# A change to a kernel

A Trainium2 kernel in raw Bass. Each change is traced through the code before it is run; then its result is given, and at the end why.

## The inputs

From the reference program:

~~~python
kernel_name = 'mk_xattn_ffn_d1_seqx_r8_200a4c'
~~~

The reference program's inputs, by name, type and shape:

~~~text
x: float32 [4, 256, 128]
ctx_1024: float32 [4, 256, 128]
L0_ffn_gate_w: float32 [128, 8]
L0_ffn_gate_b: float32 [8]
L0_ffn_w1: float32 [8, 128, 512]
L0_ffn_w3: float32 [8, 128, 512]
L0_ffn_w2: float32 [8, 512, 128]
~~~

## The kernel

This version passes the check below. Parts that the changes do not touch are left out, as marked.

~~~python
from contextlib import ExitStack
import numpy as np
import concourse.bass as bass
from concourse import mybir
P = 128
BATCH, SEQ, D = 4, 256, 128
HEADS, HEAD_DIM = 16, 8
EXPERTS, FFN, TOP_K = 8, 512, 2
EPS = 1e-5
TILES = BATCH * SEQ // P
TPB = SEQ // P
GROUPS = HEADS // 4
ROWS = 32
QK_COLS = 3 * HEAD_DIM
MAX_COL = QK_COLS + 4
# ... lines 16 to 19 left out
SCORE_COLS = SEQ + P
FT = FFN // P
TOKENS = BATCH * SEQ
SLOTS = P
SLOT_TILES = TOP_K * TOKENS // SLOTS + EXPERTS - 1
SEEN = TOKENS - SEQ
EARLY = -(-(TOP_K * SEEN - EXPERTS * (SLOTS - 1)) // SLOTS)
LATER = SLOT_TILES - EARLY
PAD_TILES = SLOT_TILES - TOP_K * TOKENS // SLOTS
PADS = EXPERTS + PAD_TILES
SLOT_ROWS = EXPERTS * TOKENS + PAD_TILES * SLOTS
WEIGHT_COL, TARGET_COL = D, D + 1
# ... lines 32 to 38 stand in the diff
        bits = np.ascontiguousarray(a, np.float32).view(np.uint32).astype(np.uint64)
        return ((bits + 0x800) & 0xFFFFF000).astype(np.uint32).view(np.float32)
    slope = np.cumprod(np.full(HEADS, 2.0 ** (-8.0 / HEADS), np.float32), dtype=np.float32)
    token = np.arange(SEQ, dtype=np.float32).reshape(TPB, P).T[:, :, None]
    q = np.zeros((P, TPB, HEADS, 8), np.float32)
    k = np.zeros((P, TPB, HEADS, 8), np.float32)
# ... lines 45 to 49 left out
    p = np.arange(P)
    fold = (p[:, None] % VHIGH == np.arange(VHIGH)) & (p[:, None] < VROWS)
    return np.concatenate([np.eye(P), np.where(p[None, :] > p[:, None], -1e30, 0.0),
                           np.where(p[:, None] > p[None, :], -1e30, 0.0),
                           q.reshape(P, -1), k.reshape(P, -1), fold], 1).astype(np.float32)
# ... lines 55 to 61 stand in the diff
    shared = np.concatenate([first_slot, full.reshape(-1), begun.reshape(-1),
                             up_to.reshape(-1), np.arange(LATER)]).astype(np.float32)
    targets = (p[:, None, None] * TILES * TOP_K + np.arange(TILES)[None, :, None] * TOP_K
               + np.arange(TOP_K)[None, None, :]).astype(np.int32).view(np.float32)
    unused = TOKENS * TOP_K + p[:, None] * PADS + np.arange(PADS)[None, :]
    unused = unused.astype(np.int32).view(np.float32)
    return np.concatenate([before, np.broadcast_to(shared, (P, shared.size)),
                           targets.reshape(P, -1), unused], 1)
def build(nc, x, ctx_in, gate_w, gate_b, w2, up_w, consts, route, out, slots, results):
# ... lines 71 to 74 left out
    with ExitStack() as stack:
        def sb(name, shape, dt=F32):
            return stack.enter_context(nc.sbuf_tensor(name, shape, dt))
        def sem(name):
            return stack.enter_context(nc.semaphore(name))
# ... lines 80 to 87 left out
        x_in = tokens[:, 0].rearrange("p (t d) -> p t d", d=D)
        x_norm = tokens[:, 1].rearrange("p (t d) -> p t d", d=D)
# ... lines 90 to 100 left out
        stats = sb("stats", [P, TILES * 2])
        veps = sb("veps", [P, TILES])
        power = sb("power", [P, TILES])
        rstd = sb("rstd", [P, TILES])
        qk_t = sb("qk_t", [P, GROUPS, 2, SEQ], F32R)
# ... lines 106 to 111 stand in the diff
        p_high = [[sb(f"p_high{i}{h}", [P, 2, SCORE_COLS], F32R) for h in range(2)]
                  for i in range(2)]
        p_low = [[sb(f"p_low{i}{h}", [P, 2, SCORE_COLS], F32R) for h in range(2)]
                 for i in range(2)]
        o_t = sb("o_t", [VROWS, GROUPS, SEQ])
        r_den = sb("r_den", [P, TPB, HALF])
        attn = sb("attn", [P, TPB, HALF, HEAD_DIM])
        x_mid = sb("x_mid", [P, TILES, D])
        pads = sb("pads", [P, PADS, ROW])
        xm = sb("xm", [P, TILES, TOP_K, ROW])
        xt = sb("xt", [P, TOKENS])
        logits = sb("logits", [P, TILES, EXPERTS])
        top = sb("top", [P, TILES, 8])
        rest = sb("rest", [P, TILES, EXPERTS])
        before_b = sb("before_b", [P, P], BF16)
        ones_b = sb("ones_b", [P, P], BF16)
        chosen = sb("chosen", [P, TILES, EXPERTS], BF16)
        best = sb("best", [P, TILES, 8])
# ... lines 130 to 137 stand in the diff
        both_places = sb("both_places", [P, TILES])
        place_i = sb("place_i", [P, TILES, TOP_K], I32)
# ... lines 140 to 159 left out
        banks = stack.enter_context(nc.psum_tensor("banks", [P, 8, 512], F32))
# ... lines 161 to 163 left out
        misc = banks[:, 7]
# ... lines 165 to 168 left out
        at = P
        first_slot = rc[:, at:at + EXPERTS]
# ... lines 171 to 175 left out
        at += LATER
        targets = rc[:, at:at + TILES * TOP_K].rearrange("p (t k) -> p t k", k=TOP_K)
        unused = rc[:, at + TILES * TOP_K:]
        def round_logits(r):
            lo, hi = ROUNDS[r]
# ... lines 181 to 187 stand in the diff
        first_s1 = ((s1, banks[:, 5:7]), (banks[:, 2:4], s1), (banks[:, 5:7], s1))
        by_sums = pv[:, SEQ:SEQ + TPB * VROWS].rearrange("p (t c) -> p t c", t=TPB)
        in_misc = misc[:, 0:TPB * VROWS].rearrange("p (t c) -> p t c", t=TPB)
        def diagonal(bank):
            return bank.rearrange("p (a b) -> p a b", b=SEQ)[:, :, 0:P]
# ... lines 193 to 202 left out
        pads_in = sem("pads_in")
# ... lines 204 to 206 left out
        y_in = [sem(f"y_in{i}") for i in range(TILES // TPB)]
        out_sem = sem("out_sem")
        dve_chain = sem("dve_chain")
# ... lines 210 to 230 left out
        x_norm_ready = sem("x_norm_ready")
        x_copied = sem("x_copied")
        x_turned = sem("x_turned")
        x_kept = sem("x_kept")
        logits_done = sem("logits_done")
        logits_kept = sem("logits_kept")
        logits_shifted = sem("logits_shifted")
        gate_exp = sem("gate_exp")
        chosen_ready = sem("chosen_ready")
        ranked = sem("ranked")
        ranks_kept = sem("ranks_kept")
        placed = sem("placed")
# ... lines 243 to 259 left out
        LAST = BATCH - 1
        @block.sync
        def _(sp):
            tiled = lambda a: a.rearrange("(n p) d -> p n d", p=P)
            sp.dma_start(x_in[:, 0:TPB], tiled(x)[:, 0:TPB]).then_inc(first_in, 16)
            sp.dma_start(k_in[:], tiled(ctx_in)[:, 0:TPB]).then_inc(k_loaded, 16)
            sp.dma_start(v_in[:], tiled(ctx_in)[:, 0:TPB]).then_inc(v_loaded, 16)
            sp.dma_start(x_in[:, TPB:], tiled(x)[:, TPB:]).then_inc(rest_in, 16)
            sp.dma_start(gate_sb[:], gate_w).then_inc(gate_in, 16)
            sp.dma_start(bias_sb[:], gate_b.partition_broadcast(P)).then_inc(gate_in, 16)
            def load_keys(b):
                sp.wait_ge(k_nat_ready, b)
                sp.dma_start(k_in[:], tiled(ctx_in)[:, ds(TPB * b, TPB)]).then_inc(k_loaded, 16)
            def load_values(b):
                sp.wait_ge(v_ready[0], b)
                sp.wait_ge(v_ready[1], b)
                sp.dma_start(v_in[:], tiled(ctx_in)[:, ds(TPB * b, TPB)]).then_inc(v_loaded, 16)
            sp.dma_start(rc[:], route).then_inc(route_in, 16)
            def fill_pads(experts):
                for e in experts:
                    sp.dma_start(slots[e * TOKENS:(e + 1) * TOKENS, :]
# ... lines 281 to 286 stand in the diff
            fill_pads(range(EXPERTS // 2))
            load_keys(2)
            fill_pads(range(EXPERTS // 2, EXPERTS))
            sp.dma_start(slots[EXPERTS * TOKENS:, :].rearrange("(n p) c -> p n c", p=P),
# ... lines 291 to 301 stand in the diff
                                          max_val=SLOT_ROWS - SLOTS)
                    sp.dma_start(xs[:, t, :], slots[ds(first, SLOTS), :]).then_inc(xs_in[t], 16)
            def load_up(t):
                if t >= UP_BUFFERS:
                    sp.wait_ge(up_done, t - UP_BUFFERS + 1)
                first = sp.value_load(tile_weights[0:1, t:t + 1], min_val=0,
                                      max_val=(EXPERTS - 1) * UP_ROWS)
                sp.dma_start(w_up[t % UP_BUFFERS][:], up_w[ds(first, UP_ROWS), :]
# ... lines 310 to 319 stand in the diff
            load_slots(range(EARLY, EARLY + 3))
            for t in range(EARLY + 1, SLOT_TILES):
                load_up(t)
# ... lines 323 to 326 left out
            sp.wait_ge(y_out, 16 * SLOT_TILES)
            for i, ts in enumerate(pieces):
                sp.dma_start(y_all[:, ts], parts[:, ts]).then_inc(y_in[i], 16)
            for i, ts in enumerate(pieces):
                sp.wait_ge(y_summed, i + 1)
                sp.dma_start(tiled(out)[:, ts], y_sum[:, ts]).then_inc(out_sem, 16)
            sp.wait_ge(out_sem, 16 * len(pieces))
        @block.tensor
        def _(pe):
            for s in (*pv_done, *pv_turned):
                pe.sem_inc(s, 1)
            def stack_group(g, bank):
                for nat, at in ((q_nat, 0), (k_nat, SEQ)):
                    for t in range(TPB):
                        src = nat[:, t * HEADS + 4 * g:t * HEADS + 4 * g + 4, :]
# ... lines 342 to 393 left out
            def turn_values(grp, to):
                for t in range(TPB):
                    for i in range(2):
                        last = nc.tensor.matmul(to[:, t, i * VHIGH:(i + 1) * VHIGH],
# ... lines 398 to 407 stand in the diff
                lo, hi = ROUNDS[r]
                for t in range(lo, hi):
                    last = nc.tensor.matmul(round_logits(r)[:, t - lo, :],
                                            xt[:, t * P:(t + 1) * P], gate_sb[:],
                                            start=True, stop=True, skip_group_check=True)
                last.then_inc(logits_done, 1)
            def rank(r):
                lo, hi = ROUNDS[r]
                ranks = round_ranks(r)
                nc.tensor.matmul(ranks[:, 0:hi - lo, :].rearrange("p t e -> p (t e)"), before_b[:],
                                 chosen[:, lo:hi].rearrange("p t e -> p (t e)"),
                                 start=True, stop=False, skip_group_check=True)
                for t in range(lo, hi):
                    last = nc.tensor.matmul(
                        ranks[:, t + 1 - lo:, :], ones_b[:],
                        chosen[:, t, :].unsqueeze(1).broadcast_to([P, hi - t, EXPERTS]),
                        start=False, stop=t == hi - 1, skip_group_check=True)
                last.then_inc(ranked, 1)
# ... lines 426 to 447 left out
            pe.wait_ge(stack_kept, GROUPS)
# ... lines 449 to 465 left out
            def sequence(b, last_one):
                for g in range(GROUPS):
                    n = 4 * b + g
                    more = [not last_one or g + ahead < GROUPS for ahead in range(4)]
                    if more[1]:
                        pe.wait_ge(q_max_ready, n + 2)
# ... lines 472 to 479 stand in the diff
                    if more[1] and not more[3]:
# ... lines 481 to 488 stand in the diff
                        scores_for_maxima((g + 3) % GROUPS, 0)
                    pe.wait_ge(pv_kept, after(n))
                    if g == 0:
                        pe.wait_ge(attn_done[1], after(b))
                    if g == 2 and not last_one:
                        pe.wait_ge(attn_done[0], after(b + 1))
                    if last_one and g == 2:
                        pe.wait_ge(q_max_ready, GROUPS * BATCH)
# ... lines 497 to 501 left out
                    if more[3] and g % 2:
                        pe.wait_ge(max_done[1], n + 3)
                        pe.wait_ge(stack_kept, n + 4)
                        scores_for_maxima((g + 3) % GROUPS, 0)
# ... lines 506 to 518 stand in the diff
                        scores_for_exp((g + 1) % GROUPS, 1)
                    pe.wait_ge(low_done[1], n + 1)
                    values(g, 1)
                    if more[3]:
                        pe.wait_ge(max_done[0], n + 4)
# ... lines 524 to 544 stand in the diff
                    pe.wait_ge(xst_done, t)
                nc.tensor.transpose(xs_ps, xs[:, t, 0:D], ident).then_inc(xs_turned, 1)
# ... lines 547 to 570 left out
            for b in range(LAST):
                sequence(b, False)
            sequence(LAST, True)
# ... lines 574 to 596 stand in the diff
                up(t)
            down(EARLY - 2)
            keep_clock(10)
# ... lines 600 to 606 stand in the diff
                    up(t)
                if t + 1 < SLOT_TILES:
                    turn_slots(t + 1)
                if t > EARLY:
                    down(t - 1)
        @block.scalar
        def _(act):
# ... lines 614 to 627 left out
            def exponentials(g, half, n):
# ... lines 629 to 632 left out
                src = s2[half][:, :, 0:SCORE_COLS]
# ... lines 634 to 645 left out
            def sequence(b, last_one):
                for g in range(GROUPS):
# ... lines 648 to 650 left out
                    elif g % 2 and not last_one:
                        exponentials(g + 1, 0, n + 1)
                        keep_sums(g, b, n)
                        keep_stack(g, misc, n + GROUPS + 1)
                        exponentials(g + 1, 1, n + 1)
                    else:
# ... lines 657 to 672 stand in the diff
                nc.scalar.activation(xt[:, lo * P:hi * P], misc[:, 0:(hi - lo) * P],
                                     ACT.Copy).then_inc(x_kept, 1)
            def copy_x(b):
# ... lines 676 to 682 stand in the diff
                nc.scalar.activation(ratio[:, lo:hi], ratio[:, lo:hi], ACT.Exp)\
                    .then_inc(gate_exp, 1)
# ... lines 685 to 694 left out
            for b in range(LAST):
                sequence(b, False)
            sequence(LAST, True)
            keep_slots(0)
# ... lines 699 to 708 stand in the diff
                silu_gate(t)
            keep_slots(EARLY)
            for t in range(EARLY, SLOT_TILES):
# ... lines 712 to 715 left out
        def _(pool):
            pool_steps = [0]
            def link(ins):
                pool_steps[0] += 1
                ins.then_inc(pool_chain, 1)
                pool.wait_ge(pool_chain, pool_steps[0])
# ... lines 722 to 724 left out
            def low_keys():
                nc.gpsimd.tensor_tensor(k_rows[:, :, 1, :].bitcast(F32R), k_src,
                                        k_rows[:, :, 0, :], ALU.subtract).then_inc(k_nat_ready, 1)
# ... lines 728 to 741 left out
            def value_columns(b, grp):
                pool.wait_ge(v_loaded, 16 * b + 16)
                for low in (False, True):
                    for t in range(TPB):
                        for i, dst in enumerate(parts(t, grp, low)):
                            at = (2 * grp + i) * 4 * HEAD_DIM
                            src = v_in[:, t, at:at + 4 * HEAD_DIM]\
# ... lines 749 to 765 left out
            def inverse_root(tiles, count):
                pool.wait_ge(var_ready, count)
                nc.gpsimd.tensor_tensor(rstd[:, tiles], veps[:, tiles], power[:, tiles], ALU.pow)\
                    .then_inc(rstd_ready, 1)
# ... lines 770 to 788 left out
            def scatter(t):
                for k in range(TOP_K):
                    nc.gpsimd.indirect_dma_start(
                        out=slots, out_offset=bass.IndirectOffsetOnAxis(place_i[:, t, k:k + 1], 0),
                        in_=xm[:, t, k, :], in_offset=None)\
                        .then_inc(slots_out[t * P // SEEN], 16)
# ... lines 795 to 826 stand in the diff
                nc.gpsimd.indirect_dma_start(
                    out=results, out_offset=bass.IndirectOffsetOnAxis(
# ... lines 829 to 831 left out
        def _(dve):
# ... lines 833 to 835 left out
            def link(ins):
                steps[0] += 1
                ins.then_inc(dve_chain, 1)
                dve.wait_ge(dve_chain, steps[0])
            var = stats[:].rearrange("p (t c) -> p t c", c=2)[:, :, 1]
            def tile_sums(src, tiles):
                for t in tiles:
                    last = nc.vector.bn_stats(bn[:, t, :], src[:, t, :])
                link(last)
            def moments(tiles, scale):
                for t in tiles:
                    last = nc.vector.bn_aggr(stats[:, 2 * t:2 * t + 2], bn[:, t, :])
                link(last)
# ... lines 849 to 855 stand in the diff
            dve.wait_ge(const_in, 16)
            nc.vector.tensor_copy(q_nat[:, :, QK_COLS:ROWS], q_const)
            nc.vector.tensor_copy(cb[:].rearrange("p a n -> p (a n)"), cf[:, 0:3 * P])\
                .then_inc(masks_ready, 1)
# ... lines 860 to 876 stand in the diff
                if half == 0 and not (isinstance(count, int) and count == 1):
                    dve.wait_ge(max_split, count - 1)
                dve.wait_ge(s1_done[half], count)
                hs = slice(2 * half, 2 * half + 2)
                nc.vector.tensor_reduce(neg_max[:, 0, hs], s1[:, :, 0:P], AX.X, ALU.max,
                                        negate=True)
                return nc.vector.tensor_reduce(neg_max[:, 1, hs], s1[:, :, P:P + SEQ], AX.X,
                                               ALU.max, negate=True).then_inc(max_done[half], 1)
            def split_maxima(count):
                if not (isinstance(count, int) and count == 1):
# ... lines 887 to 893 stand in the diff
            def place_maxima(g, count):
                dve.wait_ge(max_turned, count)
                dve.wait_ge(stack_kept, count)
                nc.vector.tensor_tensor(q_max_t[:, g, :], misc[:, 0:SEQ],
                                        qk_t[:, g, 0, :].bitcast(F32), ALU.add)\
# ... lines 899 to 933 left out
            link(x_normalised(range(7, TILES)))
# ... lines 935 to 943 stand in the diff
                dve.wait_ge(gate_in, 32)
                nc.vector.tensor_copy(before_b[:], rc[:, 0:P])
                nc.vector.memset(picks[:], 0.0)
                nc.vector.memset(best[:], NEVER)
                link(nc.vector.tensor_copy(xm[:, :, :, TARGET_COL].bitcast(I32),
# ... lines 949 to 952 left out
            def wide(r):
                lo, hi = ROUNDS[r]
                return slice(lo, hi), [P, hi - lo, EXPERTS]
            def keep_logits(r):
                ts, shape = wide(r)
                dve.wait_ge(logits_done, r + 1)
                nc.vector.tensor_tensor(logits[:, ts], round_logits(r),
                                        bias_sb[:].unsqueeze(1).broadcast_to(shape), ALU.add)\
                    .then_inc(logits_kept, 1)
            def choose(r):
                ts, shape = wide(r)
                lo, hi = ROUNDS[r]
                dve.wait_ge(logits_kept, r + 1)
# ... lines 966 to 972 stand in the diff
                for t in range(lo, hi):
# ... lines 974 to 999 stand in the diff
                                        ALU.add).then_inc(ranks_kept, 1)
                dve.wait_ge(ranks_kept, r + 1)
                nc.vector.tensor_tensor(own_place[:, ts], place[:, r, 0:hi - lo], chosen[:, ts],
                                        ALU.mult)
                link(nc.vector.tensor_tensor(at_best[:, ts], place[:, r, 0:hi - lo],
# ... lines 1005 to 1014 stand in the diff
                link(nc.vector.tensor_tensor(over[:], up_to,
                                             n_each[:].unsqueeze(1).broadcast_to(square), ALU.mult))
                link(nc.vector.tensor_reduce(n_up_to[:], over[:], AX.X, ALU.add))
                link(nc.vector.tensor_tensor(
                    passed[:, 0:count], n_up_to[:].unsqueeze(1).broadcast_to(shape),
# ... lines 1020 to 1022 left out
                nc.vector.tensor_scalar(tile_weights[:, first:first + count],
                                        tile_expert[:, 0:count], float(EXPERTS - 1), float(FFN),
                                        ALU.min, ALU.mult).then_inc(table_ready, 1)
                link(nc.vector.tensor_tensor(passed[:, 0:count], passed[:, 0:count],
                                             step[:].unsqueeze(1).broadcast_to(shape), ALU.mult))
                link(nc.vector.tensor_reduce(tile_first[:, 0:count], passed[:, 0:count], AX.X,
                                             ALU.add))
                nc.vector.scalar_tensor_tensor(tile_row[:, first:first + count],
                                               tile_first[:, 0:count], float(SLOTS),
# ... lines 1032 to 1038 stand in the diff
                link(nc.vector.tensor_reduce(n_tiles[:], over[:], AX.X, ALU.add))
                link(nc.vector.tensor_scalar(step[:], n_tiles[:], -1.0, float(EXPERTS), ALU.mult,
                                             ALU.add))
                list_tiles(n_tiles, 0, EARLY, 1)
                dve.wait_ge(rows_ready, 1)
                link(nc.vector.tensor_tensor(n_left[:], n_tiles[:], n_up_to[:], ALU.subtract))
                link(nc.vector.tensor_scalar(n_left[:], n_left[:], float(EARLY), 0.0, ALU.add,
                                             ALU.max))
                link(nc.vector.tensor_tensor(picks[:, 0:EXPERTS], n_left[:], n_tiles[:], ALU.min))
                nc.vector.tensor_scalar(first_row[:], tile_no, picks[:, 0:1], float(SLOTS),
                                        ALU.add, ALU.mult)
# ... lines 1050 to 1056 stand in the diff
                link(nc.vector.tensor_tensor(n_left[:], n_tiles[:], picks[:, 0:EXPERTS],
# ... lines 1058 to 1087 stand in the diff
                        finish_heads(b, g // 2, by_sums)
                        last = add_residual(b, g // 2)
                    if last_one and g >= 2:
                        finish_heads(b, g - 2, in_misc)
# ... lines 1092 to 1109 stand in the diff
                if t >= 2:
                    dve.wait_ge(down_done, t - 1)
                nc.vector.tensor_tensor(hid[t % 2][:], silu[t % 2][:], u_ps[t % 2], ALU.mult)\
                    .then_inc(mul_done, 1)
            def result(t):
                dve.wait_ge(down_done, t + 1)
                nc.vector.tensor_scalar(y[:, t, :], y_ps, xs[:, t, WEIGHT_COL:WEIGHT_COL + 1],
                                        None, ALU.mult).then_inc(y_done, 1)
            for b in range(BATCH):
# ... lines 1119 to 1137 stand in the diff
                if t > EARLY:
                    result(t - 1)
            for i in range(TILES // TPB):
                ts = slice(i * TPB, (i + 1) * TPB)
# ... lines 1142 to 1168 left out
~~~

## The check

Each version is built for the chip and then run in the instruction-level simulator with its race detector on. The run must end, and the outputs must be finite and agree with the reference within bounds. A version can fail by a data race, a semaphore race, a deadlock, NaN or inf, wrong values, a read of memory that it has not written, or a refusal by the build. The simulator fills memory that was never written with NaN and refuses most reads of bytes that still belong to an earlier tile.

## Change 1, to the kernel above

~~~diff
--- before.py
+++ after.py
@@ -32,7 +32,7 @@
 ROW = D + 2
 UP_BUFFERS = 6
 UP_ROWS = D * 2 * FFN // SEQ
-ROUNDS = ((0, 4), (4, 6), (6, 8))
+ROUNDS = tuple((TPB * b, TPB * (b + 1)) for b in range(BATCH))
 NEVER = 3e38
 def constants():
     def high(a):
@@ -55,7 +55,7 @@
 def routing_constants():
     p = np.arange(P)
     before = (p[:, None] < p[None, :]).astype(np.float32)
-    first_slot = np.arange(EXPERTS) * TOKENS + 1
+    first_slot = np.arange(EXPERTS) * TOKENS
     full = first_slot[:, None] + (np.arange(EXPERTS)[None, :] + 1) * SLOTS
     begun = first_slot[:, None] + np.arange(EXPERTS)[None, :] * SLOTS
     up_to = np.arange(EXPERTS)[:, None] >= np.arange(EXPERTS)[None, :]
@@ -106,6 +106,7 @@
         q_max_t = sb("q_max_t", [P, GROUPS, SEQ], F32R)
         neg_max = sb("neg_max", [P, TPB, 4])
         max_nat = sb("max_nat", [P, TPB, 4, ROWS])
+        nothing = sb("nothing", [P, 1])
         zeros = sb("zeros", [P, TPB * D])
         v_pad = sb("v_pad", [P, TPB * HEADS * VROWS + VROWS], F32R)
         probs = [sb(f"probs{i}", [P, 2, SCORE_COLS]) for i in range(2)]
@@ -130,8 +131,9 @@
         others = sb("others", [P, TILES, EXPERTS])
         is_best = sb("is_best", [P, TILES, EXPERTS])
         ratio = sb("ratio", [P, TILES])
-        share = sb("share", [P, TILES])
-        place = sb("place", [P, len(ROUNDS), TILES + 1, EXPERTS])
+        bottom = sb("bottom", [P, TILES])
+        limits = sb("limits", [P, 3])
+        place = sb("place", [P, len(ROUNDS), TPB + 1, EXPERTS])
         own_place = sb("own_place", [P, TILES, EXPERTS])
         best_place = sb("best_place", [P, TILES])
         at_best = sb("at_best", [P, TILES, EXPERTS])
@@ -181,7 +183,7 @@
             return misc[:, SEQ:SEQ + (hi - lo) * EXPERTS].rearrange("p (t e) -> p t e", e=EXPERTS)
         def round_ranks(r):
             lo, hi = ROUNDS[r]
-            bank = banks[:, 0] if r == 1 else misc
+            bank = banks[:, 0] if r == BATCH - 2 else misc
             return bank[:, SEQ:SEQ + (hi - lo + 1) * EXPERTS]\
                 .rearrange("p (t e) -> p t e", e=EXPERTS)
         k_rows = k_nat[:, :, 0:QK_COLS].rearrange("p n (r c) -> p n r c", c=HEAD_DIM)
@@ -281,6 +283,10 @@
                                  .rearrange("(n p) c -> p n c", p=P),
                                  pads[:, e:e + 1].broadcast_to([P, TOKENS // SLOTS, ROW]))\
                         .then_inc(pads_in, 16)
+            def copy_x(b):
+                sp.wait_ge(x_norm_ready, b + 1)
+                ts = slice(TPB * b, TPB * (b + 1))
+                sp.dma_start(xm[:, ts, 1, 0:D], xm[:, ts, 0, 0:D]).then_inc(x_copied, 16)
             load_keys(1)
             load_values(1)
             sp.wait_ge(pads_ready, 1)
@@ -291,11 +297,14 @@
                          pads[:, EXPERTS:]).then_inc(pads_in, 16)
             load_values(2)
             load_keys(3)
+            copy_x(0)
             load_values(3)
             for e in range(EXPERTS):
                 sp.dma_start(w_down[:, e * FFN:(e + 1) * FFN].rearrange("p (j d) -> p j d", d=D),
                              w2.rearrange("(n p) d -> p n d", p=P)[:, e * FT:(e + 1) * FT])\
                     .then_inc(w_in, 16)
+            copy_x(1)
+            copy_x(2)
             def load_slots(tiles):
                 for t in tiles:
                     first = sp.value_load(tile_row[0:1, t:t + 1], min_val=0,
@@ -310,10 +319,12 @@
                              .rearrange("(p a) c -> p (a c)", p=P))\
                     .then_inc(up_in[t % UP_BUFFERS], 16)
             sp.wait_ge(rows_ready, 1)
-            for t in range(EARLY):
+            for t in range(2):
                 load_up(t)
             sp.wait_ge(slots_out[0], 16 * TOP_K * SEEN // P)
             load_slots(range(EARLY))
+            for t in range(2, EARLY):
+                load_up(t)
             sp.wait_ge(rows_ready, 2)
             load_up(EARLY)
             sp.wait_ge(slots_out[1], 16 * TOP_K * SEQ // P)
@@ -398,10 +409,10 @@
                                                 o_t[:, 2 * grp + i, t * P:(t + 1) * P], fold,
                                                 start=True, stop=True)
                 last.then_inc(pv_turned[grp], 1)
-            def turn_x(r):
+            def turn_x(r, at=0):
                 lo, hi = ROUNDS[r]
                 for t in range(lo, hi):
-                    last = nc.tensor.transpose(misc[:, (t - lo) * P:(t - lo + 1) * P],
+                    last = nc.tensor.transpose(misc[:, at + (t - lo) * P:at + (t - lo + 1) * P],
                                                xm[:, t, 0, 0:D], ident)
                 last.then_inc(x_turned, 1)
             def gate(r):
@@ -472,8 +483,6 @@
                         pe.wait_ge(exp_done[0], after(n + 1))
                         scores_for_exp((g + 1) % GROUPS, 0)
                     if not last_one and g == 1:
-                        if b == LAST - 1:
-                            pe.wait_ge(x_kept, 1)
                         pe.wait_ge(q_nat_ready, b + 2)
                         pe.wait_ge(k_nat_ready, b + 2)
                         stack_group(0, misc)
@@ -481,8 +490,8 @@
                         pe.wait_ge(exp_done[1], after(n + 1))
                         scores_for_exp((g + 1) % GROUPS, 1)
                     if last_one and g == 1:
-                        pe.wait_ge(x_kept, 2)
-                        gate(1)
+                        pe.wait_ge(x_kept, LAST)
+                        gate(LAST - 1)
                     if more[3] and g % 2 == 0:
                         pe.wait_ge(max_done[1], n + 3)
                         pe.wait_ge(stack_kept, n + 4)
@@ -506,13 +515,16 @@
                     if more[2]:
                         pe.wait_ge(max_split, n + 3)
                         pe.wait_ge(stack_kept, GROUPS * BATCH if last_one else n + 4)
-                        if b == LAST - 1 and g == 1:
-                            gate(0)
                         if last_one and g == 1:
-                            pe.wait_ge(logits_kept, 2)
-                        if b == LAST - 1 and g == 3:
-                            pe.wait_ge(chosen_ready, 1)
-                            rank(0)
+                            pe.wait_ge(logits_kept, LAST)
+                        if 0 < b < LAST and g == 1:
+                            pe.wait_ge(x_norm_ready, b)
+                            turn_x(b - 1, SEQ)
+                        if 0 < b < LAST and g == 2:
+                            gate(b - 1)
+                        if 0 < b < LAST and g == 3:
+                            pe.wait_ge(chosen_ready, b)
+                            rank(b - 1)
                         turn_max()
                     if more[1] and more[3]:
                         pe.wait_ge(exp_done[1], after(n + 1))
@@ -524,21 +536,23 @@
                         scores_for_maxima((g + 3) % GROUPS, 1)
                     if not last_one and g:
                         pe.wait_ge(q_max_ready, n + 3)
-                        if b == LAST - 1 and g == 1:
-                            pe.wait_ge(logits_kept, 1)
-                        if b == LAST - 1 and g == 3:
-                            pe.wait_ge(ranks_kept, 1)
+                        if b and g == 1:
+                            pe.wait_ge(x_kept, b)
+                        if b and g == 2:
+                            pe.wait_ge(logits_kept, b)
+                        if b and g == 3:
+                            pe.wait_ge(ranks_kept, b)
                         stack_group(g, misc)
                     if g % 2 and not last_one:
                         pe.wait_ge(pv_kept, after(n + 1))
                         turn_values(g // 2, by_sums)
                     if last_one and g == 1:
-                        pe.wait_ge(chosen_ready, 2)
-                        rank(1)
-                    if b >= LAST - 1 and g == 0:
+                        pe.wait_ge(chosen_ready, LAST)
+                        rank(LAST - 1)
+                    if last_one and g == 0:
                         pe.wait_ge(q_max_ready, n + 3)
-                        pe.wait_ge(x_norm_ready, b)
-                        turn_x(b - (LAST - 1))
+                        pe.wait_ge(x_norm_ready, LAST)
+                        turn_x(LAST - 1)
             def turn_slots(t):
                 pe.wait_ge(xs_in[t], 16)
                 if t:
@@ -574,23 +588,23 @@
             pe.wait_ge(pv_kept, after(GROUPS * BATCH))
             turn_values(1, in_misc)
             keep_clock(30)
-            pe.wait_ge(ranks_kept, 2)
+            pe.wait_ge(ranks_kept, LAST)
             turn_slots(0)
             pe.wait_ge(table_ready, 1)
             up(0)
             turn_slots(1)
             up(1)
             pe.wait_ge(x_norm_ready, BATCH)
-            turn_x(2)
+            turn_x(LAST)
             turn_slots(2)
             pe.wait_ge(w_in, 16 * EXPERTS)
             down(0)
-            pe.wait_ge(x_kept, 3)
-            gate(2)
+            pe.wait_ge(x_kept, BATCH)
+            gate(LAST)
             up(2)
-            pe.wait_ge(chosen_ready, 3)
-            pe.wait_ge(logits_kept, 3)
-            rank(2)
+            pe.wait_ge(chosen_ready, BATCH)
+            pe.wait_ge(logits_kept, BATCH)
+            rank(LAST)
             for t in range(3, EARLY):
                 turn_slots(t)
                 down(t - 2)
@@ -600,7 +614,7 @@
             down(EARLY - 1)
             keep_clock(20)
             pe.wait_ge(table_ready, 2)
-            pe.wait_ge(ranks_kept, 3)
+            pe.wait_ge(ranks_kept, BATCH)
             turn_slots(EARLY)
             for t in range(EARLY, SLOT_TILES + 1):
                 if t < SLOT_TILES:
@@ -657,16 +671,14 @@
                         exponentials(g + 1, 0, n + 1)
                         exponentials(g + 1, 1, n + 1)
                         keep_sums(g, b, n)
-                    if b >= LAST - 1 and g == 0:
-                        keep_x(b - (LAST - 1))
+                    if last_one and g == 0:
+                        keep_x(LAST - 1)
                     if not last_one and g % 2 == 0:
                         keep_stack(g, misc, n + GROUPS + 1)
-                    if b and g == 1:
-                        copy_x(b - 1)
-                    if b == LAST - 1 and g == 2:
-                        gate_exponentials(0)
+                    if 0 < b < LAST and g == 3:
+                        gate_exponentials(b - 1)
                     if last_one and g == 1:
-                        gate_exponentials(1)
+                        gate_exponentials(LAST - 1)
             def keep_x(r):
                 act.wait_ge(x_turned, r + 1)
                 lo, hi = ROUNDS[r]
@@ -676,7 +688,7 @@
                 act.wait_ge(x_norm_ready, b + 1)
                 ts = slice(TPB * b, TPB * (b + 1))
                 nc.scalar.activation(xm[:, ts, 1, 0:D], xm[:, ts, 0, 0:D], ACT.Copy)\
-                    .then_inc(x_copied, 1)
+                    .then_inc(x_copied, 16)
             def gate_exponentials(r):
                 lo, hi = ROUNDS[r]
                 act.wait_ge(logits_shifted, r + 1)
@@ -699,10 +711,10 @@
             silu_gate(0)
             keep_slots(1)
             silu_gate(1)
-            keep_x(2)
+            keep_x(LAST)
             copy_x(LAST)
             keep_slots(2)
-            gate_exponentials(2)
+            gate_exponentials(LAST)
             silu_gate(2)
             for t in range(3, EARLY):
                 keep_slots(t)
@@ -795,32 +807,37 @@
             def places_given(r):
                 pool.wait_ge(placed, r + 1)
                 pool.wait_ge(payload_ready, r + 1)
-                pool.wait_ge(x_copied, ROUNDS[r][1] // TPB)
+                pool.wait_ge(x_copied, 16 * (r + 1))
             def sequence(b):
                 for g in range(GROUPS):
                     n = 4 * b + g
-                    if b and g == 0:
-                        inverse_root(slice(TPB * (b - 1), TPB * b), b + 2)
                     if g == 0:
                         pool.wait_ge(stacked, n + GROUPS)
                         keys(b + 1)
                     low_probs(g + 1, n + 1)
+                    if b and g == 0:
+                        inverse_root(slice(TPB * (b - 1), TPB * b), b + 2)
                     if g % 2:
                         pool.wait_ge(pv_done[1], after(n + 1))
                         value_columns(b + 1, g // 2)
+                    if b == LAST - 1 and 0 < g:
+                        if g == 1:
+                            pool.wait_ge(pads_in, 16 * (EXPERTS + 1))
+                            places_given(0)
+                        if g < 3:
+                            scatter(g - 1)
             for b in range(LAST):
                 sequence(b)
+            places_given(1)
+            scatter(2)
             inverse_root(slice(TPB * (LAST - 1), TPB * LAST), LAST + 2)
-            pool.wait_ge(pads_in, 16 * (EXPERTS + 1))
-            places_given(0)
-            for t in range(*ROUNDS[0]):
-                scatter(t)
-            places_given(1)
-            for t in range(*ROUNDS[1]):
+            scatter(3)
+            places_given(2)
+            for t in range(*ROUNDS[2]):
                 scatter(t)
             inverse_root(slice(TPB * LAST, TILES), BATCH + 2)
-            places_given(2)
-            for t in range(*ROUNDS[2]):
+            places_given(3)
+            for t in range(*ROUNDS[3]):
                 scatter(t)
             for t in range(SLOT_TILES):
                 pool.wait_ge(y_done, t + 1)
@@ -849,7 +866,10 @@
                 at = slice(tiles[0], tiles[-1] + 1)
                 nc.vector.tensor_scalar(veps[:, at], var[:, at], EPS, scale, ALU.add, ALU.mult)\
                     .then_inc(var_ready, 1)
-            nc.vector.memset(max_nat[:], 0.0)
+            nc.vector.memset(nothing[:], 0.0)
+            nc.vector.memset(limits[:, 0:1], -NEVER / 2)
+            nc.vector.memset(limits[:, 1:2], 1.0)
+            link(nc.vector.memset(max_nat[:], 0.0))
             dve.wait_ge(first_in, 16)
             tile_sums(x_in, range(0, TPB))
             moments(range(0, TPB), float(HEAD_DIM))
@@ -860,17 +880,18 @@
             dve.wait_ge(rstd_ready, 1)
             def x_normalised(tiles):
                 for t in tiles:
-                    last = nc.vector.tensor_scalar(x_norm[:, t, :], x_in[:, t, :],
-                                                   stats[:, 2 * t:2 * t + 1], rstd[:, t:t + 1],
-                                                   ALU.subtract, ALU.mult)
+                    last = nc.vector.scalar_tensor_tensor(
+                        x_norm[:, t, :], x_in[:, t, :], stats[:, 2 * t:2 * t + 1],
+                        rstd[:, t:t + 1].broadcast_to([P, D]), ALU.subtract, ALU.mult)
                 return last
             def queries(b_next):
                 src = x_norm[:, ds(TPB * b_next, TPB), :].rearrange("p n (h c) -> p (n h) c",
                                                                     c=HEAD_DIM)
                 rows = q_nat[:, :, 0:QK_COLS].rearrange("p n (r c) -> p n r c", c=HEAD_DIM)
-                link(nc.vector.tensor_copy(
-                    rows[:, :, 0:2, :].bitcast(F32R),
-                    src.unsqueeze(2).broadcast_to([P, TPB * HEADS, 2, HEAD_DIM])))
+                twice = [P, TPB * HEADS, 2, HEAD_DIM]
+                link(nc.vector.tensor_tensor(
+                    rows[:, :, 0:2, :].bitcast(F32R), src.unsqueeze(2).broadcast_to(twice),
+                    nothing[:, 0:1].unsqueeze(2).unsqueeze(3).broadcast_to(twice), ALU.add))
                 nc.vector.tensor_tensor(rows[:, :, 2, :].bitcast(F32R), src, rows[:, :, 0, :],
                                         ALU.subtract).then_inc(q_nat_ready, 1)
             def maxima(half, count, s1=s1):
@@ -887,7 +908,9 @@
                     dve.wait_ge(max_turned, count - 1)
                 dve.wait_ge(max_done[0], count)
                 dve.wait_ge(max_done[1], count)
-                link(nc.vector.tensor_copy(max_nat[:, :, :, MAX_COL].bitcast(F32R), neg_max[:]))
+                link(nc.vector.tensor_tensor(max_nat[:, :, :, MAX_COL].bitcast(F32R), neg_max[:],
+                                             nothing[:, 0:1].unsqueeze(2)
+                                             .broadcast_to([P, TPB, 4]), ALU.add))
                 nc.vector.tensor_tensor(max_nat[:, :, :, MAX_COL + 1].bitcast(F32R), neg_max[:],
                                         max_nat[:, :, :, MAX_COL], ALU.subtract)\
                     .then_inc(max_split, 1)
@@ -935,9 +958,9 @@
             def x_mid_normalised(b):
                 dve.wait_ge(rstd_ready, b + 3)
                 for t in range(TPB * b, TPB * (b + 1)):
-                    last = nc.vector.tensor_scalar(xm[:, t, 0, 0:D], x_mid[:, t, :],
-                                                   stats[:, 2 * t:2 * t + 1], rstd[:, t:t + 1],
-                                                   ALU.subtract, ALU.mult)
+                    last = nc.vector.scalar_tensor_tensor(
+                        xm[:, t, 0, 0:D], x_mid[:, t, :], stats[:, 2 * t:2 * t + 1],
+                        rstd[:, t:t + 1].broadcast_to([P, D]), ALU.subtract, ALU.mult)
                 last.then_inc(x_norm_ready, 1)
             def routing_constants_in():
                 dve.wait_ge(route_in, 16)
@@ -966,7 +989,8 @@
                 for t in range(lo, hi):
                     last = nc.vector.max(top[:, t, :], logits[:, t, :])
                 link(last)
-                nc.vector.tensor_copy(best[:, ts, 0], top[:, ts, 0])
+                nc.vector.tensor_tensor(best[:, ts, 0], top[:, ts, 0],
+                                        nothing[:].broadcast_to([P, hi - lo]), ALU.add)
                 nc.vector.tensor_tensor(ratio[:, ts], top[:, ts, 1], top[:, ts, 0], ALU.subtract)\
                     .then_inc(logits_shifted, 1)
                 link(nc.vector.memset(top[:, ts, TOP_K:], NEVER))
@@ -974,26 +998,27 @@
                     last = nc.vector.match_replace(rest[:, t, :], top[:, t, :], logits[:, t, :],
                                                    -NEVER)
                 link(last)
-                nc.vector.tensor_scalar(chosen[:, ts], rest[:, ts], -NEVER / 2, None, ALU.is_lt)\
+                limit = limits[:, 0:1].unsqueeze(2).broadcast_to(shape)
+                nc.vector.tensor_tensor(chosen[:, ts], rest[:, ts], limit, ALU.is_lt)\
                     .then_inc(chosen_ready, 1)
                 for t in range(lo, hi):
                     last = nc.vector.match_replace(others[:, t, :], best[:, t, :], logits[:, t, :],
                                                    -NEVER)
                 link(last)
-                link(nc.vector.tensor_scalar(is_best[:, ts], others[:, ts], -NEVER / 2, None,
-                                             ALU.is_lt))
+                link(nc.vector.tensor_tensor(is_best[:, ts], others[:, ts], limit, ALU.is_lt))
             def weigh(r):
                 ts, shape = wide(r)
                 dve.wait_ge(gate_exp, r + 1)
-                link(nc.vector.tensor_scalar(share[:, ts], ratio[:, ts], 1.0, None, ALU.add))
-                link(nc.vector.reciprocal(share[:, ts], share[:, ts]))
-                nc.vector.tensor_copy(xm[:, ts, 0, WEIGHT_COL], share[:, ts])
-                nc.vector.tensor_tensor(xm[:, ts, 1, WEIGHT_COL], share[:, ts], ratio[:, ts],
+                share = xm[:, ts, 0, WEIGHT_COL]
+                link(nc.vector.tensor_tensor(bottom[:, ts], ratio[:, ts],
+                                             limits[:, 1:2].broadcast_to([P, TPB]), ALU.add))
+                link(nc.vector.reciprocal(share, bottom[:, ts]))
+                nc.vector.tensor_tensor(xm[:, ts, 1, WEIGHT_COL], share, ratio[:, ts],
                                         ALU.mult).then_inc(payload_ready, 1)
             def give_places(r):
                 ts, shape = wide(r)
                 lo, hi = ROUNDS[r]
-                before = first_slot if r == 0 else place[:, r - 1, ROUNDS[r - 1][1] - ROUNDS[r - 1][0]]
+                before = first_slot if r == 0 else place[:, r - 1, TPB]
                 dve.wait_ge(ranked, r + 1)
                 nc.vector.tensor_tensor(place[:, r, 0:hi - lo + 1], round_ranks(r),
                                         before.unsqueeze(1).broadcast_to([P, hi - lo + 1, EXPERTS]),
@@ -1005,10 +1030,10 @@
                                              is_best[:, ts], ALU.mult))
                 nc.vector.tensor_reduce(both_places[:, ts], own_place[:, ts], AX.X, ALU.add)
                 link(nc.vector.tensor_reduce(best_place[:, ts], at_best[:, ts], AX.X, ALU.add))
-                nc.vector.tensor_scalar(place_i[:, ts, 0], best_place[:, ts], -1.0, None, ALU.add)
-                nc.vector.scalar_tensor_tensor(place_i[:, ts, 1], both_places[:, ts], -1.0,
-                                               best_place[:, ts], ALU.add, ALU.subtract)\
-                    .then_inc(placed, 1)
+                nc.vector.tensor_tensor(place_i[:, ts, 0], best_place[:, ts],
+                                        nothing[:].broadcast_to([P, hi - lo]), ALU.add)
+                nc.vector.tensor_tensor(place_i[:, ts, 1], both_places[:, ts], best_place[:, ts],
+                                        ALU.subtract).then_inc(placed, 1)
             square = [P, EXPERTS, EXPERTS]
             def list_tiles(n_each, first, count, signal):
                 shape = [P, count, EXPERTS]
@@ -1032,7 +1057,7 @@
                                                first_row[:, 0:count], ALU.mult, ALU.add)\
                     .then_inc(rows_ready, 1)
             def early_tiles():
-                seen = place[:, 1, ROUNDS[1][1] - ROUNDS[1][0]]
+                seen = place[:, LAST - 1, TPB]
                 nc.vector.tensor_scalar(first_row[:], tile_no, float(SLOTS), None, ALU.mult)
                 link(nc.vector.tensor_tensor(over[:], seen.unsqueeze(2).broadcast_to(square), full,
                                              ALU.is_ge))
@@ -1050,7 +1075,7 @@
                 link(nc.vector.scalar_tensor_tensor(steps_on[:], picks[:, 1:], float(EXPERTS),
                                                     picks[:, 0:EXPERTS], ALU.add, ALU.subtract))
             def later_tiles():
-                seen = place[:, 2, ROUNDS[2][1] - ROUNDS[2][0]]
+                seen = place[:, LAST, TPB]
                 link(nc.vector.tensor_tensor(over[:], seen.unsqueeze(2).broadcast_to(square), begun,
                                              ALU.is_gt))
                 link(nc.vector.tensor_reduce(n_tiles[:], over[:], AX.X, ALU.add))
@@ -1058,30 +1083,48 @@
                                              ALU.subtract))
                 link(nc.vector.tensor_tensor(step[:], steps_on[:], n_left[:], ALU.subtract))
                 list_tiles(n_left, EARLY, LATER, 2)
+            def keep_x(r):
+                lo, hi = ROUNDS[r]
+                dve.wait_ge(x_turned, r + 1)
+                nc.vector.tensor_copy(xt[:, lo * P:hi * P], misc[:, SEQ:2 * SEQ])\
+                    .then_inc(x_kept, 1)
+            def mid_sums(b):
+                tile_sums(x_mid, range(TPB * b, TPB * (b + 1)))
+                moments(range(TPB * b, TPB * (b + 1)), 1.0)
             def sequence(b, last_one):
                 for g in range(GROUPS):
                     n = 4 * b + g
+                    routes = 0 < b < LAST
                     more = [not last_one or g + ahead < GROUPS for ahead in range(4)]
                     if not last_one and g == 0:
                         dve.wait_ge(stacked, 4 * b + GROUPS)
                     low_probs(g, n)
                     if last_one and g == 1:
-                        keep_logits(1)
+                        keep_logits(LAST - 1)
+                        choose(LAST - 1)
+                    if routes and g == 1:
+                        x_mid_normalised(b - 1)
                     if more[3]:
                         maxima(0, n + 4)
                     if more[2]:
                         place_maxima((g + 2) % GROUPS, n + 3)
-                    if b and g == 0:
-                        x_mid_normalised(b - 1)
-                    if b == LAST - 1 and g == 1:
-                        keep_logits(0)
-                    if b == LAST - 1 and g == 3:
-                        give_places(0)
+                    if routes and g == 1:
+                        keep_x(b - 1)
+                    if routes and g == 2:
+                        keep_logits(b - 1)
+                    if routes and g == 3:
+                        give_places(b - 1)
+                    if last_one and g == 0:
+                        x_mid_normalised(LAST - 1)
                     if not last_one and g == 0:
                         queries(b + 1)
                     if more[3]:
                         maxima(1, n + 4)
                         split_maxima(n + 4)
+                    if routes and g == 0:
+                        mid_sums(b - 1)
+                    if routes and g == 2:
+                        choose(b - 1)
                     if last_one and g < GROUPS - 1:
                         low_probs(g + 1, n + 1, 0)
                     if not last_one and g % 2:
@@ -1092,18 +1135,15 @@
                         last = add_residual(b, g - 2)
                     if b == 0 and g == 0:
                         routing_constants_in()
-                    if b >= LAST - 1 and g == 1:
-                        choose(b - (LAST - 1))
-                    if b == LAST - 1 and g == 2:
-                        weigh(0)
+                    if routes and g == 3:
+                        weigh(b - 1)
                     if last_one and g == 1:
-                        give_places(1)
-                        weigh(1)
-                    if last_one and g == 2:
+                        give_places(LAST - 1)
+                        weigh(LAST - 1)
                         early_tiles()
                 link(last)
-                tile_sums(x_mid, range(TPB * b, TPB * (b + 1)))
-                moments(range(TPB * b, TPB * (b + 1)), 1.0)
+                if b >= LAST - 1:
+                    mid_sums(b)
             def multiply(t):
                 dve.wait_ge(up_done, t + 1)
                 dve.wait_ge(silu_done, t + 1)
@@ -1119,19 +1159,19 @@
                 sequence(b, b == LAST)
             x_mid_normalised(LAST)
             multiply(0)
-            keep_logits(2)
-            choose(2)
+            keep_logits(LAST)
+            choose(LAST)
             multiply(1)
-            give_places(2)
-            weigh(2)
+            give_places(LAST)
+            weigh(LAST)
+            result(0)
             multiply(2)
-            result(0)
+            result(1)
+            later_tiles()
             for t in range(3, EARLY):
                 multiply(t)
-                result(t - 2)
-            later_tiles()
-            for t in range(EARLY - 2, EARLY):
-                result(t)
+                result(t - 1)
+            result(EARLY - 1)
             for t in range(EARLY, SLOT_TILES + 1):
                 if t < SLOT_TILES:
                     multiply(t)
~~~

### Trace

1. The hunks, in order.
- ROUNDS becomes (0,2),(2,4),(4,6),(6,8). `first_slot` loses its +1.
- New tiles `nothing`, `bottom` and `limits`; `place` becomes [P,4,3,8]. `round_ranks` uses bank 0 for r == 2.
- SP gains `copy_x(0..2)`, DMAs adding 16 to `x_copied`; `load_up(2..4)` moves after the early slot loads.
- PE spreads turn/gate/rank of rounds 0 and 1 over sequences 1 and 2, in `misc` columns 256 and up.
- ACT keeps `keep_x(2)`, `keep_x(3)` and `copy_x(3)`, whose increment is now 16.
- Pool moves `inverse_root` after `low_probs` and scatters tiles 0 and 1 inside sequence 2.
- DVE swaps copies and scalar ops for tensor forms, takes over `keep_x(0..1)`, and moves `mid_sums`, choosing, placing and the results.

2. Index shift. Without the +1, `place` is the zero-based row. `place_i[:, ts, 0]` adds `nothing` (0), and the second place is `both_places - best_place`; both former -1 terms are gone. `full` and `begun` derive from the same `first_slot`, so `is_ge` and `is_gt` compare equally shifted numbers. Expert 0's base of 0 does not disturb the masked sums. The values agree.

3. New operands. `nothing` and `limits` columns 0 and 1 are memset before `link(nc.vector.memset(max_nat[:], 0.0))`, ahead of every read; column 2 is never read. Shapes: `limits[:, 0:1].unsqueeze(2)` broadcasts to [P,2,8], `nothing[:]` to [P,2], and `rstd[:, t:t + 1]` to [P,128]. `share` is a view of `xm[:, ts, 0, WEIGHT_COL]`, linked before it is reread. `place[:, r, 0:3]` fits TPB + 1 = 3.

4. Bank 7 in sequences 1 and 2: can `turn_x(b - 1, SEQ)` collide with a reader? At g = 1 PE has waited for `max_split` and `stack_kept`, transposes x into columns 256 to 511, then runs `turn_max`. DVE waits `max_turned` in `place_maxima`, then `x_turned` in `keep_x`. PE's next misc write, `stack_group(g, misc)`, follows waits on `q_max_ready` n+3 and `x_kept` b. At g = 2 the guard is `logits_kept` b, and at g = 3 `ranks_kept` b. Each DVE reader precedes the next PE write, so no collision appears here.

5. Increment counts from two engines. `x_kept` is raised by DVE for rounds 0 and 1 and by ACT for 2 and 3. ACT's third waits `x_turned` 3, which PE raises after waiting `x_kept` 2. Ordered. `var_ready` 3 to 6 come from `mid_sums(0..3)`, and pool's `inverse_root` waits 3, 4, 5, 6 match.

6. Deadlock candidates. In sequence 1, pool at g = 0 waits `var_ready` 3, raised by DVE's `mid_sums(0)` at its own g = 0, before DVE needs `rstd_ready` 3 at g = 1. `places_given(1)` stands before `inverse_root(LAST - 1)`; it needs `placed` 2 and `payload_ready` 2, from DVE sequence 2, and `x_copied` 32, whose DMA needs `x_norm_ready` 2 only. It proceeds. EARLY = ceil((1536 - 1016)/128) = 5, below UP_BUFFERS, so the moved `load_up` calls wait on no `up_done`.

7. Tail. PE runs `down(0)`, `gate(LAST)`, `up(2)`, `rank(LAST)`. DVE runs keep, choose, `multiply(1)`, places, weigh, `result(0)`, `multiply(2)`, `result(1)`. `result(1)` needs `down(1)`, which is PE's trip t = 3; the PE work there needs `mul_done` 2 and the y bank freed by `result(0)`. Some waits in `down` are left out; the printed order has no cycle.

8. `x_copied`: who can satisfy each wait? `places_given(r)` waits `16 * (r + 1)`.
For r = 2 the wait is 48. The next increment is ACT's `copy_x(LAST)`, needing `x_norm_ready` 4, hence `rstd_ready` 6, hence the `inverse_root(..., BATCH + 2)` that pool issues after `places_given(2)`. Ordered.
For r = 1 the wait is 32. `copy_x(2)` needs `x_norm_ready` 3, hence `rstd_ready` 5, issued after `places_given(1)`. Ordered.

9. For r = 0 the wait is 16. `copy_x(1)` needs `x_norm_ready` 2, hence `rstd_ready` 4, from `inverse_root(slice(TPB * (b - 1), TPB * b), b + 2)` at b = 2, g = 0. `places_given(0)` runs at b = 2, g = 1, later on pool. DVE's `x_mid_normalised(1)` sits early in its g = 1, after `low_probs`, and waits on nothing pool does after that wait. So `copy_x(1)` may be issued before pool's wait on 16 passes.

10. Does another line make SP see `copy_x(0)` finish first? Between the copies SP runs `load_values(3)`, waiting on `v_ready` 3 (values for sequence 2, made during sequence 1), and the `w_in` loads. None waits on `x_copied`. The DMA notes of the Trainium skill state that completion is not FIFO per issuing engine, and that two DMAs in flight on one semaphore can let a wait pass before the first has landed. So, unless a wait that pool passes earlier already covers `copy_x(0)`, 16 can be a mixture, and `scatter(0)` could read unlanded `xm[:, t, 1, 0:D]`. Elsewhere separate semaphores serve some partial waits (`xs_in[t]`, `y_in[i]`), and the shared `pads_in` and `w_in` are awaited at their totals.

11. Weighing. Shapes, banks, counts and the tail close on quoted lines. The open place is the wait on `x_copied` for 16, a semaphore that `copy_x(0)` and `copy_x(1)` both raise; in practice the first probably lands long before, so values would likely be right, but the detector judges ordering. The forecast is a semaphore race, with the doubt resting on whether the detector orders two DMAs of one queue.

Verdict before the run: it fails with a semaphore race (chance of passing: 36 in 100).

### Result

The version failed with a data race.

~~~text
RaceCondition: Single-core race (core 0)
READ(bottom) without proper synchronization with prior op WRITE(bottom) which is DVE instruction #167, but this READ is only synchronized with DVE instructions through #166.
Prior Instruction I-4142 : DVE TensorTensor wait:S[gate_exp]>=1 out=[dt.float32@bottom_set:[[8, 128], [1, 2]]] in=[dt.float32@ratio_set:[[8, 128], [1, 2]], dt.float32@limits_set+1:[[3, 128], [0, 2]]] op=AluOpType.add  update:S[dve_chain]++1
Current Instruction I-4144 : DVE Reciprocal wait:S[dve_chain]>=37 out=[dt.float32@xm_set+128:[[2080, 128], [260, 2]]] in=[dt.float32@bottom_set:[[8, 128], [1, 2]]]  update:S[dve_chain]++1
~~~

## Trying a fix

The message says that the Reciprocal I-4144 reads `bottom` after waiting `dve_chain` >= 37, which covers DVE only through #166, while the TensorTensor I-4142 that writes `bottom` is #167. At g = 3 the change runs `weigh(b - 1)` after `last = add_residual(b, g // 2)` but before `link(last)`. `link` counts in the order of its calls, yet hangs the increment on `last`, which executes before `weigh`. With 36 links counted, the residual instruction raises the semaphore to 37 and the write of `bottom` raises it to 38, so the wait for 37 passes too early. `gate_exp` >= 1 places this in sequence 1; sequence 2 has the same slip, also at the reread of `share`. A repair can count the residual's increment before `weigh` counts its own. Calling `weigh` just after `link(last)` does that and keeps the instruction order. In the last sequence nothing links between the final `add_residual` and `link(last)`.

~~~diff
--- before.py
+++ after.py
@@ -1136,6 +1136,4 @@
                     if b == 0 and g == 0:
                         routing_constants_in()
-                    if routes and g == 3:
-                        weigh(b - 1)
                     if last_one and g == 1:
                         give_places(LAST - 1)
@@ -1143,4 +1141,6 @@
                         early_tiles()
                 link(last)
+                if 0 < b < LAST:
+                    weigh(b - 1)
                 if b >= LAST - 1:
                     mid_sums(b)
~~~

The residual's increment is now counted and awaited before `weigh`, so each later wait counts its own producer. Totals and compute order stay the same, and `payload_ready` still precedes `mid_sums(2)`, so no new cycle arises. The main risk is a possible fault hidden so far: that the wait for `x_copied` 16 is met by a mixture of `copy_x(0)` and `copy_x(1)`, which step 10 describes. That makes a second failure more likely than a pass. Chance of passing: 36 in 100.

The patched version passed the check.

The run confirms that the `dve_chain` fault is gone and that the forecast's second failure, over `x_copied`, does not appear in the check; the patched version was not run on a chip. The patch cures the fault. `weigh(b - 1)` keeps its place in the instruction order and loses only its possible overlap with the end of the residual.

## Why change 1 failed

`link` adds 1 to `dve_chain` where the instruction stands, but counts it in `steps` only when `link` is called. Its waits hold only if every increment already issued has been counted; this rule comes from the code of `link`. Before the change, `weigh(0)` stood at g == 2, ahead of the g = 3 residual. A chip could read stale values here: the Trainium skill's VectorE page reports stale same-engine reads of a just-written result without a semaphore.

The trace in hindsight. Step 3 fell short. Its words that `share` is "linked before it is reread" match the calls, but the reread was not ordered: they took `link` to order whatever it wraps, and the step did not look at the link on the `bottom` add. No step visited `dve_chain` or the end of DVE's `sequence`, where `link(last)` is called later than the instruction it marks.

Steps 9 and 10 named a second possible fault: the wait for 16 on `x_copied`, a semaphore that `copy_x(0)` and `copy_x(1)` both raise. The patched version keeps those lines and the check accepted them, so step 11's forecast of a semaphore race was wrong. Its words that the counts "close on quoted lines" were false as well, since `dve_chain` was never counted. The Trainium skill's DMA page still warns of two DMAs in flight on one semaphore.

To carry over. When linked work is inserted between an instruction and a deferred `link` on it, count the semaphore's increments in issue order against the builder's counter. The late-attached increment fires early and lets every wait in between pass one step too soon.
